# A change to a kernel

A Trainium2 kernel in raw Bass. Each change is traced through the code before it is run; then its result is given, and at the end why.

## The inputs

From the reference program:

~~~python
kernel_name = 'mk_lm_tower_d1_tok_ids256_r4_54f523'
~~~

The reference program's inputs, by name, type and shape:

~~~text
x: int32 [32, 512]
L0_tok_ple_table: float32 [32000, 512]
L0_attn_Wq: float32 [64, 64]
L0_attn_bq: float32 [64]
L0_attn_Wk: float32 [64, 64]
L0_attn_bk: float32 [64]
L0_attn_Wv: float32 [64, 64]
L0_attn_bv: float32 [64]
L0_attn_Wg: float32 [64, 192]
L0_attn_bg: float32 [192]
L0_attn_input_bias: float32 [64]
L0_attn_norm_scale: float32 [64]
L0_ffn_ln1_w: float32 [64]
L0_ffn_ln2_w: float32 [64]
L0_ffn_wq: float32 [64, 64]
L0_ffn_wk: float32 [32, 64]
L0_ffn_wv: float32 [32, 64]
L0_ffn_wo: float32 [64, 64]
L0_ffn_router_w: float32 [8, 64]
L0_ffn_w1: float32 [8, 170, 64]
L0_ffn_w2: float32 [8, 64, 170]
L0_ffn_w3: float32 [8, 170, 64]
~~~

## The kernel

This version passes the check below. Parts that the changes do not touch are left out, as marked.

~~~python
import numpy as np
import concourse.bass as bass
from concourse import mybir
from concourse.alu_op_type import AluOpType as ALU
from contextlib import ExitStack
B, T, D = 32, 512, 64
P = 128
NP = B // 2
NT = T // P
G = 2 * NT
VOCAB, HIDDEN, LAYER = 32000, 512, 3
L = 64
NC = T // L
NH, NKV, HD = 4, 2, 16
NE, HID = 8, 170
REST = HID - P
NCH = NE + NE // 2
RING = 6
NEG = -1.0e30
LOADS = 24
CASTS = 6
ROW_STEPS = 6
PIECES = 3
def tower(nc, a):
    f32, bf16, i32 = mybir.dt.float32, mybir.dt.bfloat16, mybir.dt.int32
    ACT, AX = mybir.ActivationFunctionType, mybir.AxisListType.X
    pe, act, dve, pool, sp = nc.tensor, nc.scalar, nc.vector, nc.gpsimd, nc.sync
    ctx = ExitStack()
    def sb(name, shape, dt=f32):
        return ctx.enter_context(nc.sbuf_tensor(name, shape, dt))
    def dram(name, shape, dt):
        return nc.dram_tensor(name, shape, dt, kind="Internal").ap()
    with ctx:
        ident = sb("ident", [P, P])
        identb = sb("identb", [P, P], bf16)
# ... lines 36 to 53 left out
        ropeq = sb("ropeq", [P, 2, T])
        ropek = sb("ropek", [P, T])
        rw = sb("rw", [P, 2 * NE])
        w1 = sb("w1", [P, NCH, P])
        w3 = sb("w3", [P, NCH, P])
        w2 = sb("w2", [P, NCH, D])
        sele = sb("sele", [P, NE * D], bf16)
        idx = sb("idx", [P, NP * G], i32)
        idxc = sb("idxc", [P, G], i32)
        x0 = sb("x0", [P, G, D])
        xr = sb("xr", [P, G, D])
        st = sb("st", [P, 8, G])
        xc = sb("xc", [P, G, D])
# ... lines 67 to 71 left out
        ab = sb("ab", [P, 3, T])
# ... lines 73 to 107 left out
        qs = sb("qs", [P, 2 * NH, T], bf16)
        ks = sb("ks", [P, 2 * NKV, T], bf16)
        va = sb("va", [P, NT, 2 * NKV, 32])
# ... lines 111 to 119 left out
        hx = sb("hx", [P, G, D])
        xf = sb("xf", [P, T])
        xh = sb("xh", [P, T])
        xg = sb("xg", [P, RING, T])
        lg = sb("lg", [P, 15, G, NE])
        ls = sb("ls", [P, 12, G])
        wp = sb("wp", [P, G, PIECES, NE], bf16)
        wT = sb("wT", [P, 2, T], bf16)
        sl = sb("sl", [P, 2, 2, T])
        moT = sl[:, 0, 0, :]
        xsq, x2sq = [ab[:, q, :].rearrange("p (g d) -> p g d", d=D) for q in range(2)]
        fl = pr[:, 0, 0, :].rearrange("p (g d) -> p g d", d=D)
        ynT = hnT
        yn = x2[:, :, :].rearrange("p (t b) (h d) -> p t b h d", b=2, h=NH)
        hsq = atm[:, 0, :].rearrange("p (g d) -> p g d", d=D)
        hh = sb("hh", [P, 2, 2, T])
        ot = sb("ot", [P, G, D])
        maskf = mn[:, 1, 0:2 * P]
        self32 = ab[:, 0, 0:NE * D]
        psum = ctx.enter_context(nc.psum_tensor("psum", [P, 8, T], f32))
        banks = [psum[:, i, :] for i in range(8)]
        h1pair, h3pair, obank, ybank = psum[:, 2:4, :], psum[:, 4:6, :], banks[7], banks[7]
        sring, ering = banks[0:2], (banks[0], banks[1], banks[5])
        qscr = dram("qscr", [PIECES * HD, 2 * NH, T], bf16)
        kscr = dram("kscr", [PIECES * HD, 2 * NKV, T], bf16)
        mscr = dram("mscr", [PIECES, 2 * NH, T], bf16)
        SKEW = dict(f=0, g=1, m=2, q=2, b=3, a=4, e=4, h=4, x=5, c=5, d=5)
        SLOTS = [row.split() for row in (
            "x0 x1 c0 m0 b38 b39 b5 g1",
            "c1 d1 x2 b40 b41 m1 m2 g2 a32 m3 a33",
            "c2 d2 x3 m4 m5",
            "c3 x4 b6 d3 b7 a34 m6 g3 g4 m18 f0",
# ... lines 152 to 159 left out
        SECOND = ("c22 g10 e2 g19 c23 e7 m17 g11 b23 e8 q0 b24 g12 g13 b25 q1 e11 g14 q2 b26 b27 "
                  "e12 g15 q3 q4 b28 e3 g16 b29 b30 h0 e4 b31").split()
        ORDER = [step for row in SLOTS for step in row] + SECOND
        READ_ACT = list(ORDER)
        READ_DVE = list(ORDER)
        READ_POOL = list(ORDER)
        MAXIMA = [(f"b{6 + 8 * b + 2 * t + x}", b, t, h, m) for b in range(2) for t in range(NT) for x in range(2)
                  for m in [2 if t < 2 else 1] for h in range(2 * x, 2 * x + 2, m)]
        EXPS = [(f"b{23 + NT * b + t}", b, t, h, m) for b in range(2) for t in range(NT)
                for m in [(1, 1, 2, 4)[t]] for h in range(0, NH, m)]
        READ = dict(g4=[("xT", 1)], g5=[("qT", 1)], g6=[("kT", 1)], g7=[("si", 1)], g8=[("gx", 1)], g9=[("gx", 2)],
                    g15=[("uT", 1)],
                    m0=[("ktok", 1)], m1=[("utok", 1)], m2=[("atm", 1)], m3=[("atm", 2)], m4=[("dlt", 1)],
                    m5=[("dlt", 2)], m7=[("stT", 1)], m8=[("stT", 2)], m9=[("hgT", 1)], m10=[("ht", 1)],
                    m11=[("dabs", 1)],
                    q0=[("hnT", 1)], q1=[("t1", 1)], q2=[("t2", 1)], q3=[("t1", 2), ("t2", 2)], b5=[("va", 1)],
                    b22=[("mrow", 1)], a32=[("yn", 1)], a33=[("yn", 2)], a34=[("ynT", 1)], a35=[("x2", 1), ("hx", 1)],
                    e0=[("xf", 1)], e2=[("lg", 1)], e3=[("wT", 1)], c23=[("ot", 1)],
                    **{f"x{e}": [("xg", e + 1)] for e in range(NE)})
        TWIN = dict(m2="m3", m4="m5")
        TENANTS = [x for step in ORDER if step in READ and step not in TWIN.values()
                   for x in (step, TWIN.get(step)) if x]
        NTH = {step: 1 + [t for t in TENANTS if t[0] == step[0]].index(step) for step in TENANTS}
        BUSY = {0: [("b6", "b21"), ("b23", "b30")], 1: [("b6", "b21"), ("b23", "b30")],
                2: [("h0", f"c{NCH - 2}")], 3: [("h0", f"c{NCH - 2}")],
                4: [("c0", f"c{NCH - 1}")], 5: [("c0", f"c{NCH - 1}"), ("b23", "b30")],
                7: [("c0", "c22"), ("b24", "b31")]}
        def taken(bank, at):
            spans = [(ORDER.index(a), ORDER.index(b)) for a, b in BUSY.get(bank, ())]
            return any(a <= at <= b if a <= b else (at >= a or at <= b) for a, b in spans)
        BANK, used = {}, {bank: bank for bank in range(8)}
        for step in TENANTS:
# ... lines 192 to 195 left out
        USERS = [[] for _ in range(8)]
        for step in ORDER:
# ... lines 198 to 211 left out
        PER = dict(
# ... lines 213 to 219 left out
            hc=1, hsq2=1, m_var=1, ml_v=1, mr_v=1,
            ml_bits=1, ml_half=1, ml_guess=1, ml_newton=12, hn=1, y0=1,
            hy=1, y0b=1, hnT=1, t1=2, t2=2, qr=2, p1=2, r1=2, p2=2, p3=2, qk_out=32, qk_in=16 * 7, va=1,
            smax=len(MAXIMA),
            mp=5, mrow=1, m_out=16, m_in=16, pexp=len(EXPS), yT=2, rden=2, yn=2, ynT=1, x2=1, hx=1, x2sq=1, b_var=1,
            b_v=1, b_bits=1, b_half=1, b_guess=1, b_newton=12, fl=1,
            xf=1, xh=1, xg=NE, hxc=1, lg=1, r_dve=21, r_act=1, wp=5, wT=1,
            silu=NCH, hh=NCH, moT=1, ot=1, out=32,
            pe_gate=7, pe_mem=11, pe_qk=4, pe_attn=2, pe_tail=4, pe_prep=3, pe_gain=NE, pe_moe=1, pe_s=len(MAXIMA),
            pe_st=len(EXPS), pe_pv=8,
            pe_h1=NCH, pe_h3=NCH, pe_down=NCH)
        s = {name: ctx.enter_context(nc.semaphore(name)) for name in PER}
        loaded = ctx.enter_context(nc.semaphore("loaded"))
        idx_in = ctx.enter_context(nc.semaphore("idx_in"))
        rows = ctx.enter_context(nc.semaphore("rows"))
        cleared = ctx.enter_context(nc.semaphore("cleared"))
        cast = ctx.enter_context(nc.semaphore("cast"))
        setup = ctx.enter_context(nc.semaphore("setup"))
        PE_OF = dict(g="pe_gate", m="pe_mem", q="pe_qk", b="pe_attn", a="pe_tail", e="pe_prep", x="pe_gain", c="pe_moe")
        def upto(name, n, k=1):
            return n * PER[name] + k
        def full(name, n):
            return upto(name, n, PER[name])
        def later(n):
            return type(n) is not int or n > 0
        FIRST = SKEW["c"] + 1
        def active(it):
            return [c for c in SKEW if 0 <= it - SKEW[c] < NP]
        def before(step, bank, it, stages):
            mine = [u for u in USERS[bank] if u[0][0] in stages]
            at = [u[0] for u in mine].index(step)
            if at > 0:
                prev, reads = mine[at - 1]
            else:
                last = active(it - 1) if type(it) is int else list(SKEW)
                mine = [u for u in USERS[bank] if u[0][0] in last]
                if not mine:
                    return []
                (prev, reads), it = mine[-1], it - 1
            return [(name, upto(name, it - SKEW[prev[0]], k)) for name, k in reads]
        def run(program, engine):
            for it in range(FIRST):
                program(it, active(it))
            with engine.Fori(FIRST, NP) as it:
                program(it, list(SKEW))
            for it in range(NP, NP + SKEW["c"]):
                program(it, active(it))
        def bc(t, n):
            return t.unsqueeze(2).to_broadcast([t.shape[0], t.shape[1], n])
        def rsqrt_guess(site, n, tiny):
            dve.tensor_scalar(out=tiny[2].bitcast(i32), in0=tiny[0].bitcast(i32), scalar1=1, scalar2=None,
                              op0=ALU.arith_shift_right).then_inc(s[site + "_bits"], 1)
            dve.tensor_scalar(out=tiny[1], in0=tiny[0], scalar1=-0.5, scalar2=None,
                              op0=ALU.mult).then_inc(s[site + "_half"], 1)
            dve.wait_ge(s[site + "_bits"], upto(site + "_bits", n))
            dve.tensor_scalar(out=tiny[4].bitcast(i32), in0=tiny[2].bitcast(i32), scalar1=-1.0,
                              scalar2=float(0x5F3759DF), op0=ALU.mult, op1=ALU.add).then_inc(s[site + "_guess"], 1)
# ... lines 277 to 298 left out
        def _(_e):
            sp.dma_start(idx[:, :], a["idx"]).then_inc(idx_in, 16)
            for dst, name in ((ident, "ident"), (maskf, "maskf"), (chunkmask, "chunkmask"), (batchmask, "batchmask"),
                              (restart, "restart"), (onesbd, "onesbd"), (rev, "rev"), (proj, "proj"), (bias, "bias"),
                              (ibias, "ibias"), (nscale, "nscale"), (ln1, "ln1"), (ln2, "ln2"), (wq, "wq"),
                              (wk, "wk"), (wv, "wv"), (wo, "wo"), (ropeq, "ropeq"), (ropek, "ropek"), (rw, "rw"),
                              (w1, "w1"), (w3, "w3"), (w2, "w2")):
                sp.dma_start(dst if type(dst) is bass.AP else dst[(slice(None),) * len(dst.shape)],
                             a[name]).then_inc(loaded, 16)
            sp.dma_start(self32, a["sele"]).then_inc(loaded, 16)
            def program(it, stages):
                for step in [x for x in ORDER if x[0] in stages]:
                    n = it - SKEW[step[0]]
                    misc = banks[BANK[step]] if step in BANK else None
                    if step == "b41":
                        sp.wait_ge(s["p3"], upto("p3", n, 1))
                        sp.dma_start(qscr.rearrange("(p d) g t -> (d g) p t", p=PIECES),
                                     qp[:, :, :]).then_inc(s["qk_out"], 16)
                        sp.wait_ge(s["p3"], upto("p3", n, 2))
                        sp.dma_start(kscr.rearrange("(p d) g t -> (d g) p t", p=PIECES),
                                     kp[:, :, :]).then_inc(s["qk_out"], 16)
                        sp.wait_ge(s["qk_out"], full("qk_out", n))
                        if later(n):
                            sp.wait_ge(s["pe_st"], full("pe_st", n - 1))
                        for dst, src, at, rows, frm in (
                                (qs, qscr, 0, 16, 0), (qs, qscr, 16, 16, 0), (qs, qscr, 32, 32, 0),
                                (qs, qscr, 64, 32, 16), (ks, kscr, 0, 48, 0), (ks, kscr, 48, 32, 0),
                                (ks, kscr, 80, 16, 0)):
                            sp.dma_start(dst[at:at + rows, :, :], src[frm:frm + rows, :, :]).then_inc(s["qk_in"], 16)
                    if step == "b22":
                        sp.wait_ge(s["mrow"], upto("mrow", n))
                        sp.dma_start(mscr.rearrange("p g t -> (p g) t"), mrow[:, :]).then_inc(s["m_out"], 16)
                        sp.wait_ge(s["m_out"], full("m_out", n))
                        sp.dma_start(qs[PIECES * 2 * HD:PIECES * 2 * HD + PIECES, :, :], mscr).then_inc(s["m_in"], 16)
                    if step == "c23":
                        sp.wait_ge(s["ot"], upto("ot", n))
                        for b in range(2):
                            dst = a["out"][bass.ds(n * 2 + b, 1), :, :].rearrange("o (i p) d -> p (o i) d", p=P)
                            src = ot[:, :, :].rearrange("p (i b) d -> p i b d", b=2)[:, :, b, :]
                            sp.dma_start(dst, src).then_inc(s["out"], 16)
            run(program, sp)
            sp.wait_ge(s["out"], full("out", NP - 1))
        @block.tensor
        def _(_e):
            def mm(out, lhsT, rhs, start=True, stop=True, **k):
                return pe.matmul(out, lhsT, rhs, start=start, stop=stop, **k)
            def four(step, src):
                misc = banks[BANK[step]]
                for t in range(NT):
                    last = pe.transpose(misc[:, t * P:(t + 1) * P], src(t), ident[:, :])
                last.then_inc(s[PE_OF[step[0]]], 1)
            def done(step, last):
                last.then_inc(s[PE_OF[step[0]]], 1)
            pe.wait_ge(loaded, 16 * LOADS)
            pe.wait_ge(cleared, 9)
            pe.wait_ge(cast, CASTS)
            def down(n, j):
                pe.wait_ge(s["hh"], upto("hh", n, j + 1))
                for b in range(2):
                    last = mm(obank[D * b:D * b + D, :], w2[:, j, :], hh[:, j % 2, b, :],
                              start=j == 0, stop=j == NCH - 1)
                last.then_inc(s["pe_down"], 1)
            def up(n, j):
                if j:
                    pe.wait_ge(s["silu"], upto("silu", n, j))
                for b in range(2):
                    last = mm(h1pair[:, b, :], w1[D * b:D * b + D, j, :], xh[D * b:D * b + D, :])
                last.then_inc(s["pe_h1"], 1)
            def pv(n, k):
                b, t = k // NT, k % NT
                pe.wait_ge(s["pexp"], upto("pexp", n, len([x for x in EXPS if (x[1], x[2]) <= (b, t)])))
                if t == 0 and b:
                    pe.wait_ge(s["yT"], upto("yT", n, 1))
                for h in range(NH):
                    last = mm(ybank[32 * h:32 * h + 32, t * P:T], va[:, t, b * NKV + h // 2, :],
                              pr[:, k % 2, h, 0:T - t * P], start=t == 0, stop=t == NT - 1)
                last.then_inc(s["pe_pv"], 1)
            def program(it, stages):
                for step in [x for x in ORDER if x[0] in stages]:
# ... lines 378 to 457 left out
                    if c == "b" and 6 <= k <= 21:
# ... lines 459 to 463 left out
                        for u, (_, b, t, h, m) in [x for x in enumerate(MAXIMA) if x[1][0] == step]:
# ... lines 465 to 467 left out
                            for x in range(m):
                                mm(sring[u % 2][:, x * w:(x + 1) * w], qs[:, b * NH + h + x, t * P:(t + 1) * P],
                                   ks[:, b * NKV + (h + x) // 2, 0:w], stop=False)
                                last = mm(sring[u % 2][:, x * w + t * P:(x + 1) * w], identb[:, :], maskb[:, 0:P],
                                          start=False)
                            last.then_inc(s["pe_s"], 1)
                    if step == "b22":
                        pe.wait_ge(s["mp"], full("mp", n))
# ... lines 476 to 515 left out
                        four(step, lambda t: fl[:, 2 * t:2 * t + 2, :].rearrange("p b d -> p (b d)"))
                    if step == "e2":
                        pe.wait_ge(s["xf"], upto("xf", n))
                        for t in range(NT):
                            last = mm(misc[:, 2 * t * NE:2 * (t + 1) * NE], xf[:, t * P:(t + 1) * P], rw[:, :])
                        done(step, last)
                    if c == "x":
                        pe.wait_ge(s["wT"], upto("wT", n))
                        for b in range(2):
                            last = mm(misc[D * b:D * b + D, :], sele[:, k * D:(k + 1) * D], wT[:, b, :])
                        done(step, last)
                    if step == "e3":
                        pe.wait_ge(s["wp"], full("wp", n))
                        for g in range(G):
                            col = (g % 2) * T + (g // 2) * P
                            last = pe.transpose(misc[:, :].bitcast(bf16)[0:PIECES * NE, col:col + P],
                                                wp[:, g, :, :].rearrange("p a b -> p (a b)"), identb[:, :])
                        done(step, last)
                    if c == "c" and k < NCH:
                        if k == 0:
                            for bank in (4, 5, 7):
                                for name, value in before(step, bank, it, stages):
                                    pe.wait_ge(s[name], value)
                        pair, part = k // 3, k % 3
                        if part == 0:
                            pe.wait_ge(s["xg"], upto("xg", n, 2 * pair + 2))
                        if part == 0 and k:
                            pe.wait_ge(s["hh"], upto("hh", n, k))
# ... lines 544 to 550 left out
                        else:
                            for j in range(2):
                                for b in range(2):
                                    last = mm(h3pair[D * j:D * j + D, b, :], w3[D * b:D * b + D, k, D * j:D * j + D],
                                              xg[D * b:D * b + D, (2 * pair + j) % RING, :])
                        last.then_inc(s["pe_h3"], 1)
                    if step == "h0":
                        pe.wait_ge(s["xh"], upto("xh", n))
                        for bank in (2, 3):
                            for name, value in before(step, bank, it, stages):
# ... lines 561 to 571 left out
        def _(_e):
            act.wait_ge(loaded, 16 * LOADS)
            def program(it, stages):
                for step in [x for x in READ_ACT if x[0] in stages]:
# ... lines 576 to 578 left out
                    if step == "g1":
                        act.wait_ge(s["xc"], upto("xc", n))
                        act.activation(xsq[:, :, :], xc[:, :, :], ACT.Square).then_inc(s["xsq"], 1)
                        act.wait_ge(s["x0"], full("x0", n))
                        act.activation(xm[:, :, :], x0[:, :, :], ACT.Copy).then_inc(s["xm"], 1)
                    if step == "g4":
                        act.wait_ge(s["pe_gate"], upto("pe_gate", n, NTH[step]))
# ... lines 586 to 653 left out
                    if step in ("b40", "b41"):
                        x, rows, dst = (0, P, qp) if step == "b40" else (1, D, kp)
                        act.wait_ge(s["r1"], upto("r1", n, x + 1))
                        act.activation(dst[0:rows, 1, :], t1[0:rows, x, :], ACT.Copy).then_inc(s["p2"], 1)
                    if step == "b5":
                        if later(n):
                            act.wait_ge(s["pe_pv"], full("pe_pv", n - 1))
                        act.wait_ge(s["pe_attn"], upto("pe_attn", n, NTH[step]))
                        act.activation(va[:, :, :, 0:HD].rearrange("p t g d -> p (t g) d"),
                                       misc[:, 0:NT * D].rearrange("p (t d) -> p t d", d=HD),
                                       ACT.Copy).then_inc(s["va"], 1)
                    if step == "b22":
                        act.wait_ge(s["pe_attn"], upto("pe_attn", n, NTH[step]))
                        act.activation(mrow[:, :], misc[:, :].bitcast(bf16)[0:PIECES * 2 * NH, 0:T],
                                       ACT.Copy).then_inc(s["mrow"], 1)
                    if c == "b" and 23 <= k <= 30:
                        q = k - 23
                        b, t = q // NT, q % NT
                        if q == NT + 1:
                            act.wait_ge(s["pe_pv"], upto("pe_pv", n, NT))
                            act.activation(yT[:, 0, :], ybank[:, :], ACT.Copy).then_inc(s["yT"], 1)
                        if q >= 2:
                            act.wait_ge(s["pe_pv"], upto("pe_pv", n, q - 1))
# ... lines 677 to 682 left out
                    if step == "b31":
                        act.wait_ge(s["pe_pv"], upto("pe_pv", n, 8))
                        act.activation(yT[:, 1, :], ybank[:, :], ACT.Copy).then_inc(s["yT"], 1)
                    if step == "a34":
                        act.wait_ge(s["pe_tail"], upto("pe_tail", n, NTH[step]))
                        act.activation(ynT[:, :], misc[:, :], ACT.Copy).then_inc(s["ynT"], 1)
                    if step == "a36":
                        act.wait_ge(s["x2"], upto("x2", n))
                        act.activation(x2sq[:, :, :], x2[:, :, :], ACT.Square).then_inc(s["x2sq"], 1)
                    if step == "e0":
                        act.wait_ge(s["pe_prep"], upto("pe_prep", n, NTH[step]))
                        act.activation(xf[:, :], misc[:, :], ACT.Copy, scale=ln2[:, 0:1]).then_inc(s["xf"], 1)
                    if step == "e1":
                        if later(n):
                            act.wait_ge(s["pe_h1"], full("pe_h1", n - 1))
                            act.wait_ge(s["xg"], full("xg", n - 1))
                        act.wait_ge(s["xf"], upto("xf", n))
                        act.activation(xh[:, :], xf[:, :], ACT.Copy).then_inc(s["xh"], 1)
                    if step == "e7":
                        act.wait_ge(s["r_dve"], upto("r_dve", n, 2))
                        act.activation(lg[:, 2, :, :], lg[:, 1, :, :], ACT.Exp).then_inc(s["r_act"], 1)
                    if step == "e3":
                        act.wait_ge(s["pe_prep"], upto("pe_prep", n, NTH[step]))
                        act.activation(wT[0:PIECES * NE, :, :].rearrange("p b t -> p (b t)"),
                                       misc[:, :].bitcast(bf16)[0:PIECES * NE, :], ACT.Copy).then_inc(s["wT"], 1)
                    if step == "h0" or (c == "c" and k < NCH - 1):
                        u = 0 if c == "h" else k + 1
                        if u >= 2:
                            act.wait_ge(s["hh"], upto("hh", n, u - 1))
                        act.wait_ge(s["pe_h1"], upto("pe_h1", n, u + 1))
                        act.activation(sl[:, u % 2, :, :], h1pair, ACT.Silu).then_inc(s["silu"], 1)
                    if step == "c22":
                        act.wait_ge(s["pe_down"], full("pe_down", n))
                        act.activation(moT[:, :], obank[:, :], ACT.Copy).then_inc(s["moT"], 1)
            run(program, act)
        @block.vector
        def _(_e):
            tt, ts, stt = dve.tensor_tensor, dve.tensor_scalar, dve.scalar_tensor_tensor
            steps = 0
            def row(ins):
                nonlocal steps
                steps += 1
                ins.then_inc(rows, 1)
                dve.wait_ge(rows, steps)
# ... lines 727 to 735 left out
            casts = 0
            def link(ins):
                nonlocal casts
                casts += 1
                ins.then_inc(cast, 1)
                dve.wait_ge(cast, casts)
            dve.wait_ge(loaded, 16 * LOADS)
            link(dve.tensor_copy(out=sele[:, :], in_=self32))
            link(dve.tensor_copy(out=identb[:, :], in_=ident[:, :]))
            link(dve.tensor_copy(out=maskb[:, :], in_=maskf))
            link(tt(out=bi[:, 0:1], in0=bias[:, 3:4], in1=ibias[:, :], op=ALU.add))
            link(ts(out=bi[:, 0:1], in0=bi[:, 0:1], scalar1=0.1, scalar2=None, op0=ALU.mult))
            link(ts(out=bi[:, 1:2], in0=bias[:, 4:5], scalar1=-1.0, scalar2=None, op0=ALU.mult))
            assert casts == CASTS, casts
            dve.wait_ge(cleared, 9)
            def program(it, stages):
                for step in [x for x in READ_DVE if x[0] in stages]:
                    n = it - SKEW[step[0]]
                    misc = banks[BANK[step]] if step in BANK else None
                    c, k = step[0], int(step[1:])
                    if step == "g1":
# ... lines 757 to 772 left out
                    if step == "g6":
                        dve.wait_ge(s["pe_gate"], upto("pe_gate", n, NTH[step]))
                        if later(n):
                            dve.wait_ge(s["hgT"], upto("hgT", n - 1))
                        ts(out=kT[:, :], in0=misc[:, :], scalar1=bias[:, 1:2], scalar2=D ** -0.5, op0=ALU.add,
                           op1=ALU.mult).then_inc(s["kT"], 1)
                    if step == "g11":
                        dve.wait_ge(s["gln"], upto("gln", n))
                        for q, name in ((1, "lf"), (2, "lso")):
                            stt(out=mn[:, q, :], in0=mn[:, q, :], scalar=0.0, in1=ab[:, q, :], op0=ALU.min,
                                op1=ALU.subtract).then_inc(s[name], 1)
                    if step == "g13":
                        dve.wait_ge(s["si"], upto("si", n))
# ... lines 786 to 953 left out
                    if step == "e4":
                        dve.wait_ge(s["hx"], upto("hx", n))
                        if later(n):
                            dve.wait_ge(s["out"], full("out", n - 1))
                        dve.tensor_copy(out=ot[:, :, :], in_=hx[:, :, :]).then_inc(s["hxc"], 1)
                    if step == "e2":
                        dve.wait_ge(s["pe_prep"], upto("pe_prep", n, NTH[step]))
                        dve.tensor_copy(out=lg[:, 0, :, :].rearrange("p g e -> p (g e)"),
                                        in_=misc[:, 0:G * NE]).then_inc(s["lg"], 1)
                        dve.wait_ge(s["lg"], upto("lg", n))
                    if step in ("e2", "e8", "e11", "e12"):
                        done = {"e2": 0, "e8": 2, "e11": 11, "e12": 17}[step]
                        def link(ins):
                            nonlocal done
                            done += 1
                            ins.then_inc(s["r_dve"], 1)
                            dve.wait_ge(s["r_dve"], upto("r_dve", n, done))
                        def most(q, src):
                            link(dve.tensor_reduce(out=r[q], in_=src, axis=AX, op=ALU.max))
# ... lines 973 to 977 left out
                    if step == "e8":
                        dve.wait_ge(s["r_act"], upto("r_act", n))
                        link(dve.tensor_reduce(out=r[1], in_=x[2], axis=AX, op=ALU.add))
                        link(dve.reciprocal(out=r[2], in_=r[1]))
# ... lines 982 to 993 left out
                        link(tt(out=x[10], in0=x[9], in1=bc(r[6], NE), op=ALU.is_equal))
                        link(tt(out=x[11], in0=x[6], in1=x[10], op=ALU.add))
                    if step == "e12":
                        link(tt(out=x[12], in0=x[11], in1=x[3], op=ALU.mult))
                        link(stt(out=r[7], in0=r[3], scalar=1e-9, in1=r[5], op0=ALU.add, op1=ALU.add))
                        link(dve.reciprocal(out=r[8], in_=r[7]))
                        link(tt(out=x[13], in0=x[12], in1=bc(r[8], NE), op=ALU.mult))
                        assert done == PER["r_dve"], done
                        if later(n):
                            dve.wait_ge(s["wT"], upto("wT", n - 1))
                        dve.tensor_copy(out=wp[:, :, 0, :], in_=x[13]).then_inc(s["wp"], 1)
                        dve.wait_ge(s["wp"], upto("wp", n, 1))
                        tt(out=x[14], in0=x[13], in1=wp[:, :, 0, :], op=ALU.subtract).then_inc(s["wp"], 1)
                        dve.wait_ge(s["wp"], upto("wp", n, 2))
                        dve.tensor_copy(out=wp[:, :, 1, :], in_=x[14]).then_inc(s["wp"], 1)
                        dve.wait_ge(s["wp"], upto("wp", n, 3))
                        tt(out=wp[:, :, 2, :], in0=x[14], in1=wp[:, :, 1, :], op=ALU.subtract).then_inc(s["wp"], 2)
                    if c == "x":
                        if k == 0:
                            dve.wait_ge(s["xh"], upto("xh", n))
                        if k == 0 and later(n):
                            dve.wait_ge(s["pe_h3"], full("pe_h3", n - 1))
                        if k >= RING:
                            dve.wait_ge(s["pe_h3"], upto("pe_h3", n, 3 * ((k - RING) // 2) + 3))
                        dve.wait_ge(s["pe_gain"], upto("pe_gain", n, NTH[step]))
                        tt(out=xg[:, k % RING, :], in0=misc[:, :], in1=xh[:, :], op=ALU.mult).then_inc(s["xg"], 1)
                    if c == "c" and k < NCH:
                        dve.wait_ge(s["silu"], upto("silu", n, k + 1))
                        dve.wait_ge(s["pe_h3"], upto("pe_h3", n, k + 1))
                        if k >= 2:
                            dve.wait_ge(s["pe_down"], upto("pe_down", n, k - 1))
                        tt(out=hh[:, k % 2, :, :], in0=h3pair, in1=sl[:, k % 2, :, :],
                           op=ALU.mult).then_inc(s["hh"], 1)
                    if step == "c23":
                        dve.wait_ge(s["pe_moe"], upto("pe_moe", n, NTH[step]))
                        dve.wait_ge(s["hxc"], upto("hxc", n))
                        tt(out=ot[:, :, :].rearrange("p g d -> p (g d)"), in0=misc[:, :],
                           in1=ot[:, :, :].rearrange("p g d -> p (g d)"), op=ALU.add).then_inc(s["ot"], 1)
            run(program, dve)
        @block.gpsimd
        def _(_e):
            tt = pool.tensor_tensor
            presets = 0
            for ap, v in ((qs[96:P, :, :], 0.0), (ks[96:P, :, :], 0.0), (va[:, :, :, :], 0.0), (wT[:, :, :], 0.0),
                          (wdec[:, :], 1.0), (mext[:, 0:1], 0.0), (half3[:, :], 1.5),
                          (ks[96:96 + PIECES, :, :], 1.0), (va[:, :, :, HD:HD + 1], 1.0)):
                presets += 1
                pool.memset(ap, v).then_inc(cleared, 1)
                pool.wait_ge(cleared, presets)
            pool.wait_ge(loaded, 16 * LOADS)
            pool.wait_ge(rows, ROW_STEPS)
            def program(it, stages):
                for step in [x for x in READ_POOL if x[0] in stages]:
                    n = it - SKEW[step[0]]
                    misc = banks[BANK[step]] if step in BANK else None
                    if step == "f0":
# ... lines 1050 to 1058 left out
                        for g in range(G):
                            pool.indirect_dma_start(
                                out=x0[:, g, :], out_offset=None, in_=a["table"],
                                in_offset=bass.IndirectOffsetOnAxis(ap=idxc[:, g:g + 1], axis=0)).then_inc(s["x0"], 16)
                    if step == "g2":
                        newton("g", n, g_tiny)
                    if step == "g15":
# ... lines 1066 to 1070 left out
                        pool.wait_ge(s["so"], upto("so", n))
                        tt(out=hw[:, :], in0=wexp[:, :], in1=ab[:, 2, :], op=ALU.mult).then_inc(s["hw"], 1)
                    if step == "g16":
                        pool.wait_ge(s["wqx"], upto("wqx", n))
# ... lines 1075 to 1088 left out
                    if step == "a38":
                        pool.wait_ge(s["b_newton"], full("b_newton", n))
                        pool.wait_ge(s["x2"], upto("x2", n))
                        if later(n):
                            pool.wait_ge(s["xf"], full("xf", n - 1))
                        tt(out=fl[:, :, :], in0=x2[:, :, :], in1=bc(b_tiny[4], D), op=ALU.mult).then_inc(s["fl"], 1)
                    if step == "a37":
# ... lines 1096 to 1114 left out
                    if step == "b42":
                        pool.wait_ge(s["y0"], upto("y0", n))
                        if later(n):
                            pool.wait_ge(s["hx"], upto("hx", n - 1))
                        tt(out=hy[:, :, :], in0=h1[:, :, :], in1=y0[:, :, :], op=ALU.add).then_inc(s["hy"], 1)
                        pool.tensor_copy(out=y0b[:, :, :], in_=y0[:, :, :]).then_inc(s["y0b"], 1)
                    if step in ("q2", "q4"):
                        x, rows = (0, P) if step == "q2" else (1, D)
                        pool.wait_ge(s["t2"], upto("t2", n, x + 1))
                        tt(out=qr[0:rows, x, :], in0=t1[0:rows, x, :], in1=t2[0:rows, x, :],
                           op=ALU.add).then_inc(s["qr"], 1)
                    if step in ("b38", "b39"):
                        x, rows, dst = (0, P, qp) if step == "b38" else (1, D, kp)
                        pool.wait_ge(s["p1"], upto("p1", n, x + 1))
                        tt(out=t1[0:rows, x, :], in0=qr[0:rows, x, :], in1=dst[0:rows, 0, :],
                           op=ALU.subtract).then_inc(s["r1"], 1)
                    if step in ("b40", "b41"):
                        x, rows, dst = (0, P, qp) if step == "b40" else (1, D, kp)
                        pool.wait_ge(s["p2"], upto("p2", n, x + 1))
                        tt(out=dst[0:rows, 2, :], in0=t1[0:rows, x, :], in1=dst[0:rows, 1, :],
                           op=ALU.subtract).then_inc(s["p3"], 1)
            run(program, pool)
    return nc
def _host(x):
    def bd(w):
        z = np.zeros((2 * w.shape[0], 2 * w.shape[1]), np.float32)
        z[:w.shape[0], :w.shape[1]] = w
        z[w.shape[0]:, w.shape[1]:] = w
        return z
    def twice(v):
        return np.ascontiguousarray(np.tile(np.reshape(v, (-1, 1)), (2, 1)))
# ... lines 1146 to 1152 left out
    h["restart"] = np.tile((np.arange(T) % L != 0).astype(np.float32), (P, 1))
    h["onesbd"] = (r[:, None] // D == np.arange(2)[None, :]).astype(np.float32)
    h["rev"] = np.tile(NE - np.arange(NE, dtype=np.float32), (P, 1))
# ... lines 1156 to 1161 left out
    h["nscale"] = np.tile(x["L0_attn_norm_scale"], (P, 1))
    h["ln1"], h["ln2"] = twice(x["L0_ffn_ln1_w"]), twice(x["L0_ffn_ln2_w"])
    swap = (np.arange(HD) + HD // 2) % HD
    def heads(w, n, order):
        w = np.transpose(np.reshape(w, (n, HD, D))[:, order, :], (2, 1, 0))
        z = np.zeros((2, D, HD, 2, n), np.float32)
        z[0, :, :, 0, :] = w
        z[1, :, :, 1, :] = w
        return np.reshape(z, (P, HD * 2 * n))
# ... lines 1171 to 1191 left out
        h[name] = np.concatenate([z, z], 0)
    z = np.zeros((P, NCH, D), np.float32)
    for j, parts in enumerate(chunks):
        for e, first, count, at in parts:
            z[at:at + count, j, :] = np.transpose(x["L0_ffn_w2"][e, :, first:first + count])
    h["w2"] = z
    z = np.zeros((P, NE, D), np.float32)
    for p in range(PIECES):
        for e in range(NE):
            z[p * NE + e, e, :] = 1.0
    h["sele"] = np.reshape(z, (P, NE * D))
    h["idx"] = np.reshape(np.transpose(np.reshape(x["x"], (NP, 2, NT, P)), (3, 0, 2, 1)), (P, NP * G))
    h["table"] = np.reshape(x["L0_tok_ple_table"], (VOCAB * HIDDEN // D, D))
    return {k: np.ascontiguousarray(v) for k, v in h.items()}
def kernel(**inputs):
    import concourse.bacc as bacc
    from concourse.bass_utils import run_bass_kernel_spmd
    arrays = _host({k: np.asarray(v) for k, v in inputs.items()})
    nc = bacc.Bacc("TRN2", target_bir_lowering=False, num_devices=1)
    a = {k: nc.dram_tensor("in_" + k, v.shape, mybir.dt.from_np(v.dtype), kind="ExternalInput").ap()
         for k, v in arrays.items()}
    a["out"] = nc.dram_tensor("out", (B, T, D), mybir.dt.float32, kind="ExternalOutput").ap()
    tower(nc, a)
    r = run_bass_kernel_spmd(nc, [{"in_" + k: v for k, v in arrays.items()}], core_ids=[0])
    return r.results[0]["out"]
~~~

## The check

Each version is built for the chip and then run in the instruction-level simulator with its race detector on. The run must end, and the outputs must be finite and agree with the reference within bounds. A version can fail by a data race, a semaphore race, a deadlock, NaN or inf, wrong values, a read of memory that it has not written, or a refusal by the build. The simulator fills memory that was never written with NaN and refuses most reads of bytes that still belong to an earlier tile. The race detector takes semaphore waits and drains, with what follows from them, as order. Queue order serves between TensorE's matmuls and transposes, except in the row-tile case below; on another engine it does not order a compute instruction's write after an earlier compute instruction's read, whatever the distance. It also counts as data races, when nothing orders them, two engines on one PSUM bank and 32-partition quadrant, reads included; two matmuls from different row tiles of one tiling mode into one bank and quadrant; and two Pool instructions in which different Q7 cores both read or both write the same 16 partitions, the cores being counted from each operand's start partition. A wait on an engine's compute instruction covers its earlier compute instructions. Most reads of SBUF or PSUM bytes last written under another tensor's name are refused, padding included.

## Change 1, to the kernel above

~~~diff
--- before.py
+++ after.py
@@ -17,8 +17,8 @@
 NCH = NE + NE // 2
 RING = 6
 NEG = -1.0e30
-LOADS = 24
-CASTS = 6
+LOADS = 23
+CASTS = 5
 ROW_STEPS = 6
 PIECES = 3
 def tower(nc, a):
@@ -57,7 +57,6 @@
         w1 = sb("w1", [P, NCH, P])
         w3 = sb("w3", [P, NCH, P])
         w2 = sb("w2", [P, NCH, D])
-        sele = sb("sele", [P, NE * D], bf16)
         idx = sb("idx", [P, NP * G], i32)
         idxc = sb("idxc", [P, G], i32)
         x0 = sb("x0", [P, G, D])
@@ -123,8 +122,7 @@
         xg = sb("xg", [P, RING, T])
         lg = sb("lg", [P, 15, G, NE])
         ls = sb("ls", [P, 12, G])
-        wp = sb("wp", [P, G, PIECES, NE], bf16)
-        wT = sb("wT", [P, 2, T], bf16)
+        wT = sb("wT", [2 * NE, T])
         sl = sb("sl", [P, 2, 2, T])
         moT = sl[:, 0, 0, :]
         xsq, x2sq = [ab[:, q, :].rearrange("p (g d) -> p g d", d=D) for q in range(2)]
@@ -135,13 +133,13 @@
         hh = sb("hh", [P, 2, 2, T])
         ot = sb("ot", [P, G, D])
         maskf = mn[:, 1, 0:2 * P]
-        self32 = ab[:, 0, 0:NE * D]
         psum = ctx.enter_context(nc.psum_tensor("psum", [P, 8, T], f32))
         banks = [psum[:, i, :] for i in range(8)]
         h1pair, h3pair, obank, ybank = psum[:, 2:4, :], psum[:, 4:6, :], banks[7], banks[7]
         sring, ering = banks[0:2], (banks[0], banks[1], banks[5])
         qscr = dram("qscr", [PIECES * HD, 2 * NH, T], bf16)
         kscr = dram("kscr", [PIECES * HD, 2 * NKV, T], bf16)
+        wscr = dram("wscr", [2, NE, T], f32)
         mscr = dram("mscr", [PIECES, 2 * NH, T], bf16)
         SKEW = dict(f=0, g=1, m=2, q=2, b=3, a=4, e=4, h=4, x=5, c=5, d=5)
         SLOTS = [row.split() for row in (
@@ -174,8 +172,7 @@
                     m11=[("dabs", 1)],
                     q0=[("hnT", 1)], q1=[("t1", 1)], q2=[("t2", 1)], q3=[("t1", 2), ("t2", 2)], b5=[("va", 1)],
                     b22=[("mrow", 1)], a32=[("yn", 1)], a33=[("yn", 2)], a34=[("ynT", 1)], a35=[("x2", 1), ("hx", 1)],
-                    e0=[("xf", 1)], e2=[("lg", 1)], e3=[("wT", 1)], c23=[("ot", 1)],
-                    **{f"x{e}": [("xg", e + 1)] for e in range(NE)})
+                    e0=[("xf", 1)], e2=[("lg", 1)], e3=[("wT", 1)], c23=[("ot", 1)])
         TWIN = dict(m2="m3", m4="m5")
         TENANTS = [x for step in ORDER if step in READ and step not in TWIN.values()
                    for x in (step, TWIN.get(step)) if x]
@@ -223,9 +220,9 @@
             smax=len(MAXIMA),
             mp=5, mrow=1, m_out=16, m_in=16, pexp=len(EXPS), yT=2, rden=2, yn=2, ynT=1, x2=1, hx=1, x2sq=1, b_var=1,
             b_v=1, b_bits=1, b_half=1, b_guess=1, b_newton=12, fl=1,
-            xf=1, xh=1, xg=NE, hxc=1, lg=1, r_dve=21, r_act=1, wp=5, wT=1,
+            xf=1, xh=1, xg=NE, hxc=1, lg=1, r_dve=21, r_act=1, wT=1, w_out=16, wb=32 * NE,
             silu=NCH, hh=NCH, moT=1, ot=1, out=32,
-            pe_gate=7, pe_mem=11, pe_qk=4, pe_attn=2, pe_tail=4, pe_prep=3, pe_gain=NE, pe_moe=1, pe_s=len(MAXIMA),
+            pe_gate=7, pe_mem=11, pe_qk=4, pe_attn=2, pe_tail=4, pe_prep=3, pe_moe=1, pe_s=len(MAXIMA),
             pe_st=len(EXPS), pe_pv=8,
             pe_h1=NCH, pe_h3=NCH, pe_down=NCH)
         s = {name: ctx.enter_context(nc.semaphore(name)) for name in PER}
@@ -235,7 +232,7 @@
         cleared = ctx.enter_context(nc.semaphore("cleared"))
         cast = ctx.enter_context(nc.semaphore("cast"))
         setup = ctx.enter_context(nc.semaphore("setup"))
-        PE_OF = dict(g="pe_gate", m="pe_mem", q="pe_qk", b="pe_attn", a="pe_tail", e="pe_prep", x="pe_gain", c="pe_moe")
+        PE_OF = dict(g="pe_gate", m="pe_mem", q="pe_qk", b="pe_attn", a="pe_tail", e="pe_prep", c="pe_moe")
         def upto(name, n, k=1):
             return n * PER[name] + k
         def full(name, n):
@@ -305,7 +302,6 @@
                               (w1, "w1"), (w3, "w3"), (w2, "w2")):
                 sp.dma_start(dst if type(dst) is bass.AP else dst[(slice(None),) * len(dst.shape)],
                              a[name]).then_inc(loaded, 16)
-            sp.dma_start(self32, a["sele"]).then_inc(loaded, 16)
             def program(it, stages):
                 for step in [x for x in ORDER if x[0] in stages]:
                     n = it - SKEW[step[0]]
@@ -330,6 +326,22 @@
                         sp.dma_start(mscr.rearrange("p g t -> (p g) t"), mrow[:, :]).then_inc(s["m_out"], 16)
                         sp.wait_ge(s["m_out"], full("m_out", n))
                         sp.dma_start(qs[PIECES * 2 * HD:PIECES * 2 * HD + PIECES, :, :], mscr).then_inc(s["m_in"], 16)
+                    if step == "e3":
+                        sp.wait_ge(s["wT"], upto("wT", n))
+                        if later(n):
+                            sp.wait_ge(s["wb"], full("wb", n - 1))
+                        sp.dma_start(wscr.rearrange("b e t -> (b e) t"), wT[:, :]).then_inc(s["w_out"], 16)
+                    if step[0] == "x":
+                        k = int(step[1:])
+                        if k == 0:
+                            sp.wait_ge(s["w_out"], full("w_out", n))
+                        if k == 0 and later(n):
+                            sp.wait_ge(s["pe_h3"], full("pe_h3", n - 1))
+                        if k >= RING:
+                            sp.wait_ge(s["pe_h3"], upto("pe_h3", n, 3 * ((k - RING) // 2) + 3))
+                        for b in range(2):
+                            sp.dma_start(xg[D * b:D * b + D, k % RING, :],
+                                         wscr[b, k, :].partition_broadcast(D)).then_inc(s["wb"], 16)
                     if step == "c23":
                         sp.wait_ge(s["ot"], upto("ot", n))
                         for b in range(2):
@@ -350,7 +362,7 @@
             def done(step, last):
                 last.then_inc(s[PE_OF[step[0]]], 1)
             pe.wait_ge(loaded, 16 * LOADS)
-            pe.wait_ge(cleared, 9)
+            pe.wait_ge(cleared, 8)
             pe.wait_ge(cast, CASTS)
             def down(n, j):
                 pe.wait_ge(s["hh"], upto("hh", n, j + 1))
@@ -519,17 +531,11 @@
                         for t in range(NT):
                             last = mm(misc[:, 2 * t * NE:2 * (t + 1) * NE], xf[:, t * P:(t + 1) * P], rw[:, :])
                         done(step, last)
-                    if c == "x":
-                        pe.wait_ge(s["wT"], upto("wT", n))
-                        for b in range(2):
-                            last = mm(misc[D * b:D * b + D, :], sele[:, k * D:(k + 1) * D], wT[:, b, :])
-                        done(step, last)
                     if step == "e3":
-                        pe.wait_ge(s["wp"], full("wp", n))
-                        for g in range(G):
-                            col = (g % 2) * T + (g // 2) * P
-                            last = pe.transpose(misc[:, :].bitcast(bf16)[0:PIECES * NE, col:col + P],
-                                                wp[:, g, :, :].rearrange("p a b -> p (a b)"), identb[:, :])
+                        pe.wait_ge(s["r_dve"], full("r_dve", n))
+                        for t in range(NT):
+                            last = pe.transpose(misc[0:2 * NE, t * P:(t + 1) * P],
+                                                lg[:, 13, 2 * t:2 * t + 2, :].rearrange("p b e -> p (b e)"), ident[:, :])
                         done(step, last)
                     if c == "c" and k < NCH:
                         if k == 0:
@@ -703,8 +709,9 @@
                         act.activation(lg[:, 2, :, :], lg[:, 1, :, :], ACT.Exp).then_inc(s["r_act"], 1)
                     if step == "e3":
                         act.wait_ge(s["pe_prep"], upto("pe_prep", n, NTH[step]))
-                        act.activation(wT[0:PIECES * NE, :, :].rearrange("p b t -> p (b t)"),
-                                       misc[:, :].bitcast(bf16)[0:PIECES * NE, :], ACT.Copy).then_inc(s["wT"], 1)
+                        if later(n):
+                            act.wait_ge(s["w_out"], full("w_out", n - 1))
+                        act.activation(wT[:, :], misc[0:2 * NE, :], ACT.Copy).then_inc(s["wT"], 1)
                     if step == "h0" or (c == "c" and k < NCH - 1):
                         u = 0 if c == "h" else k + 1
                         if u >= 2:
@@ -740,14 +747,13 @@
                 ins.then_inc(cast, 1)
                 dve.wait_ge(cast, casts)
             dve.wait_ge(loaded, 16 * LOADS)
-            link(dve.tensor_copy(out=sele[:, :], in_=self32))
             link(dve.tensor_copy(out=identb[:, :], in_=ident[:, :]))
             link(dve.tensor_copy(out=maskb[:, :], in_=maskf))
             link(tt(out=bi[:, 0:1], in0=bias[:, 3:4], in1=ibias[:, :], op=ALU.add))
             link(ts(out=bi[:, 0:1], in0=bi[:, 0:1], scalar1=0.1, scalar2=None, op0=ALU.mult))
             link(ts(out=bi[:, 1:2], in0=bias[:, 4:5], scalar1=-1.0, scalar2=None, op0=ALU.mult))
             assert casts == CASTS, casts
-            dve.wait_ge(cleared, 9)
+            dve.wait_ge(cleared, 8)
             def program(it, stages):
                 for step in [x for x in READ_DVE if x[0] in stages]:
                     n = it - SKEW[step[0]]
@@ -997,26 +1003,10 @@
                         link(tt(out=x[12], in0=x[11], in1=x[3], op=ALU.mult))
                         link(stt(out=r[7], in0=r[3], scalar=1e-9, in1=r[5], op0=ALU.add, op1=ALU.add))
                         link(dve.reciprocal(out=r[8], in_=r[7]))
+                        if later(n):
+                            dve.wait_ge(s["wT"], upto("wT", n - 1))
                         link(tt(out=x[13], in0=x[12], in1=bc(r[8], NE), op=ALU.mult))
                         assert done == PER["r_dve"], done
-                        if later(n):
-                            dve.wait_ge(s["wT"], upto("wT", n - 1))
-                        dve.tensor_copy(out=wp[:, :, 0, :], in_=x[13]).then_inc(s["wp"], 1)
-                        dve.wait_ge(s["wp"], upto("wp", n, 1))
-                        tt(out=x[14], in0=x[13], in1=wp[:, :, 0, :], op=ALU.subtract).then_inc(s["wp"], 1)
-                        dve.wait_ge(s["wp"], upto("wp", n, 2))
-                        dve.tensor_copy(out=wp[:, :, 1, :], in_=x[14]).then_inc(s["wp"], 1)
-                        dve.wait_ge(s["wp"], upto("wp", n, 3))
-                        tt(out=wp[:, :, 2, :], in0=x[14], in1=wp[:, :, 1, :], op=ALU.subtract).then_inc(s["wp"], 2)
-                    if c == "x":
-                        if k == 0:
-                            dve.wait_ge(s["xh"], upto("xh", n))
-                        if k == 0 and later(n):
-                            dve.wait_ge(s["pe_h3"], full("pe_h3", n - 1))
-                        if k >= RING:
-                            dve.wait_ge(s["pe_h3"], upto("pe_h3", n, 3 * ((k - RING) // 2) + 3))
-                        dve.wait_ge(s["pe_gain"], upto("pe_gain", n, NTH[step]))
-                        tt(out=xg[:, k % RING, :], in0=misc[:, :], in1=xh[:, :], op=ALU.mult).then_inc(s["xg"], 1)
                     if c == "c" and k < NCH:
                         dve.wait_ge(s["silu"], upto("silu", n, k + 1))
                         dve.wait_ge(s["pe_h3"], upto("pe_h3", n, k + 1))
@@ -1034,7 +1024,7 @@
         def _(_e):
             tt = pool.tensor_tensor
             presets = 0
-            for ap, v in ((qs[96:P, :, :], 0.0), (ks[96:P, :, :], 0.0), (va[:, :, :, :], 0.0), (wT[:, :, :], 0.0),
+            for ap, v in ((qs[96:P, :, :], 0.0), (ks[96:P, :, :], 0.0), (va[:, :, :, :], 0.0),
                           (wdec[:, :], 1.0), (mext[:, 0:1], 0.0), (half3[:, :], 1.5),
                           (ks[96:96 + PIECES, :, :], 1.0), (va[:, :, :, HD:HD + 1], 1.0)):
                 presets += 1
@@ -1118,6 +1108,12 @@
                             pool.wait_ge(s["hx"], upto("hx", n - 1))
                         tt(out=hy[:, :, :], in0=h1[:, :, :], in1=y0[:, :, :], op=ALU.add).then_inc(s["hy"], 1)
                         pool.tensor_copy(out=y0b[:, :, :], in_=y0[:, :, :]).then_inc(s["y0b"], 1)
+                    if step[0] == "x":
+                        k = int(step[1:])
+                        if k == 0:
+                            pool.wait_ge(s["xh"], upto("xh", n))
+                        pool.wait_ge(s["wb"], upto("wb", n, 32 * (k + 1)))
+                        tt(out=xg[:, k % RING, :], in0=xg[:, k % RING, :], in1=xh[:, :], op=ALU.mult).then_inc(s["xg"], 1)
                     if step in ("q2", "q4"):
                         x, rows = (0, P) if step == "q2" else (1, D)
                         pool.wait_ge(s["t2"], upto("t2", n, x + 1))
@@ -1195,11 +1191,6 @@
         for e, first, count, at in parts:
             z[at:at + count, j, :] = np.transpose(x["L0_ffn_w2"][e, :, first:first + count])
     h["w2"] = z
-    z = np.zeros((P, NE, D), np.float32)
-    for p in range(PIECES):
-        for e in range(NE):
-            z[p * NE + e, e, :] = 1.0
-    h["sele"] = np.reshape(z, (P, NE * D))
     h["idx"] = np.reshape(np.transpose(np.reshape(x["x"], (NP, 2, NT, P)), (3, 0, 2, 1)), (P, NP * G))
     h["table"] = np.reshape(x["L0_tok_ple_table"], (VOCAB * HIDDEN // D, D))
     return {k: np.ascontiguousarray(v) for k, v in h.items()}
~~~

### Trace

**Step 1. Hunks in order.**
- LOADS 24→23 and CASTS 6→5.
- `sele`, `wp` and `self32` go. `wT` becomes fp32 `[16, 512]`, and DRAM `wscr` `[2, 8, 512]` fp32 is new.
- READ loses x0..x7, so they hold no PSUM tenancy.
- PER loses `wp` and `pe_gain`, and gains `w_out=16` and `wb=256`. PE_OF loses x.
- SP loses the `sele` load. It gains e3 (`wT` → `wscr`) and x0..x7 (two broadcasts each into `xg` slot k % 6, on `wb`).
- PE: cleared 9→8, the x matmuls go, and e3 makes four fp32 transposes of `lg[:, 13]`.
- ACT e3 copies `misc[0:16, :]` into `wT` after a `w_out` wait.
- DVE: the sele cast goes, cleared is 8, the wT wait moves ahead of x[13], and the splits and the x product go.
- Pool: the wT memset goes, and x0..x7 multiply `xg` by `xh` in place.
- `_host` drops `sele`.

**Step 2. Setup counts.** The load list is `idx` on `idx_in`, then 23 names on `loaded`: ident through ibias are 10, nscale, ln1, ln2, wq are 14, wk, wv, wo, ropeq, ropek, rw are 20, and w1, w3, w2 are 23. The wait is 16·23 = 368, which matches. The remaining casts are identb, maskb and three on `bi`, so 5. The presets are qs, ks, va, wdec, mext, half3, ks, va, so 8. All three match their waits.

**Step 3. Layout of the weights.** For t, `lg[:, 13, 2t:2t+2, :]` is `[128, 16]` with column b·8+e, since the old code used g = 2t+b. The transpose lands on `misc[0:16, t*128:(t+1)*128]`, fp32 in and out, against fp32 `ident`. Four of them cover 512 columns, one 2 KiB bank. `wT` row b·8+e, column token, matches `"b e t -> (b e) t"`. `wscr[b, k, :]` then reaches partitions 64b..64b+63, the same batch halves the old matmul wrote. The values need no bf16 split, so precision does not get worse.

**Step 4. Is e3 ordered?** PE waits `r_dve` full = 21n+21, and the assert makes x[13] the 21st link. DVE rewrites x[13] for n only after `wT` n-1, whose ACT copy followed `pe_prep`, so the transposes have read it. ACT overwrites `wT` after `w_out` n-1 reached its full 16. The initial bytes of `wT` are all written by that copy: 16 rows × 512. The memset is not needed.

**Step 5. Is `wscr` ordered?** SP writes it for n after `wb` full n-1, a total over all 16 broadcasts of the previous pair, so no reader is left. The x0 step waits `w_out` full n before reading. Pair n's e3 runs at iteration n+4 and its x steps at n+5. In one iteration x0 to x7 are for n-1 and must be issued before e3 of n on SP. The printed slots hold x0..x4, while e3 is in SECOND. The slots of x5..x7 are in partly omitted rows, but they belong to SLOTS, which precede SECOND if their names appear there. No contradiction is visible.

**Step 6. Removal of DVE's x block.** Its waits were `xh`, `pe_h3` full n-1, `pe_h3` for k ≥ 6, and `pe_gain`. Pool takes `xh`, and SP takes both `pe_h3` waits. For x6, SP waits for 3 of pair n: c0, c1, c2 have read slots 0 and 1. For x7 the value is 3·0+3 = 3, the same. PE reached those reads only after `xg`, so Pool's in-place write is also behind the new DMA. ACT's e1 rewrite of `xh` waits `xg` full n-1, now counted by Pool, which is the reader. These close.

**Step 7. Can SP, Pool and PE lock?** All three take steps in ORDER. Pool x0 needs SP x0, which needs `w_out` and the previous `pe_h3`. PE c0 needs `xg` 2, and x1 precedes c0 in the first row. SP's b41 needs Pool's b41, listed before anything SP issues later. Each wait points to an earlier step or to one at the same position with its producer first. No cycle shows.

**Step 8. Operand rules.** Pool's product uses fp32 SBUF operands on 128 partitions and none in PSUM. SP DMAs touch SBUF and DRAM only, and a source may repeat. Each Pool core works on its own 16 partitions. Space shrinks overall: `sele` and `wp` leave, and fp32 `wT` at 2 KiB equals the old bf16 size. The new bank allocation rests on partly omitted code; the printed lines show no failure there.

**Step 9. Do the `wb` waits identify their broadcasts?** SP runs:
`for b in range(2): sp.dma_start(xg[...], wscr[...]).then_inc(s["wb"], 16)`
Pool runs `pool.wait_ge(s["wb"], upto("wb", n, 32 * (k + 1)))`.
For n = 0, k = 0 the wait is 32. SP issues x0's two DMAs, then x1's two. Between x0 and x1 the first slot row holds nothing for SP, and x1 has no wait of its own: `w_out` and `pe_h3` are asked only at k == 0, `pe_h3` again at k ≥ 6. Four DMAs can be in flight, able to add 64 in all, while Pool waits for 32.

**Step 10. Does a queue order close this?** The Trainium skill's page on DMA bandwidth and descriptors says completion is not FIFO per issuing engine. It warns that two in-flight DMAs sharing one semaphore can let an earlier DMA's threshold pass before it has landed. Thus 32 can be reached with early engine completions of x1's broadcasts while x0's b = 1 half is still being written. Pool would then read and write `xg[64:128, 0, :]` under that DMA. Nothing on Pool waits for anything further.

**Step 11. Other trips.** At k = 1 the wait is 64; x2's broadcasts come before b41's waits on SP, so it is equally open. At k = 7 the wait is 256, the total, and the next pair's x0 waits for `pe_h3` full, so that one is sound. The other shared DMA semaphores printed (`qk_out`, `qk_in`, `x0`, `out`, `loaded`) are waited on at full totals, except that `upto` is not used on them midway, so the partial waits on `wb` stand alone.

**Step 12. Forecast.** The strongest fault is `wb`: x0's wait for 32 can be met by different sets of increments from four concurrent DMAs. This structure exists on every run. Its consequence would be a data race on `xg`, but the ambiguous wait comes first. Setup counts, layout and deadlock checks closed. The expected failure is a semaphore race.

Verdict before the run: it fails with a semaphore race (chance of passing: 7 in 100).

### Result

The version failed with a semaphore race.

~~~text
SemaphoreRace: Pool (I-8520) waits for semaphore $221 wb >= 32, which can be met by SP (I-112) (incremented it to 16), SP (I-113) (incremented it to 32) and also by SP (I-116) (incremented it to 80), SP (I-117) (incremented it to 96): on hardware the wait may pass after either.
~~~

## Trying a fix

Steps 9 and 10 found this fault. SP's I-112 and I-113 are the x0 broadcasts, taking `wb` to 16 and 32; I-116 and I-117 can stand in for them in Pool's wait for 32. A repair must make each later broadcast pair follow the landing of the pair before it.

~~~diff
--- before.py
+++ after.py
@@ -338,4 +338,6 @@
                         if k == 0 and later(n):
                             sp.wait_ge(s["pe_h3"], full("pe_h3", n - 1))
+                        if k:
+                            sp.wait_ge(s["wb"], upto("wb", n, 32 * k))
                         if k >= RING:
                             sp.wait_ge(s["pe_h3"], upto("pe_h3", n, 3 * ((k - RING) // 2) + 3))
~~~

Before x_k broadcasts start, SP has seen 32·k of the pair, so only two DMAs on `wb` are ever in flight and Pool's wait for 32·(k+1) needs both. For x0, the wait in e3 for `wb` full of pair n-1 does the same. SP waits only for its own DMAs, so no cycle arises, and no semaphore or space is added. The remaining risk is an ordering that the removed DVE steps supplied to left-out lines. Chance of passing: 82 in 100.

The patched version passed the check.

The pass confirms that ordering the broadcasts closes the race; the patched version was not run on a chip. The patch cures the fault but adds more order than needed: each pair of broadcasts waits for the one before, so the overlap between steps is given up. "A repair must make each later broadcast pair follow the landing" is too strong: a semaphore for each x step would also do.

## Why change 1 failed

The deciding rule is in the Trainium skill's DMA page: completion is not FIFO per issuing engine, and DMAs in flight that share a semaphore can let an earlier threshold pass early.

Before the change the product on DVE waited for `pe_gain`, raised by matmuls of one engine that complete in order.

A chip would be harmed too: Pool could multiply part of an `xg` slot before its broadcast landed, and the late write would replace the product. How often is not run.

The trace in hindsight. The forecast was right. Steps 9 and 10 decided it: a partial wait on `wb` while later broadcasts on it are in flight.

Step 9 says "Four DMAs can be in flight, able to add 64 in all", and step 12 repeats "four concurrent DMAs". For pair 0 the count is six and 96, since x2 also precedes b41's waits, as step 11 itself notes; the message's 96 agrees. There b41 is the limit, because its `p3` wait needs Pool's b40, which follows Pool's x2.

Step 5 on the slots of x5 to x7, and step 8 on bank allocation, rested on left-out lines. The patched version keeps both parts, so its pass settles those doubts and step 7's deadlock question for the check.

To carry over. When a change moves a producer from a compute engine to a stream of DMAs, list every DMA that can be in flight on each semaphore, and check for every wait that each increment it does not count is ordered after the wait, or after the increments that it does count. A running threshold is sound when that holds, as in the patched version.
